# A change to a kernel

A Trainium2 kernel in Tile for eight cores. Each change is traced through the code before it is run; then its result is given, and at the end why.

## The inputs

From the reference program:

~~~python
kernel_name = 'mk_xattn_ffn_d1_seqx_r8_9e6e47'
~~~

The reference program's inputs, by name, type and shape, before any split over the cores:

~~~text
x: bfloat16 [16, 128, 256]
fside_S2_0: bfloat16 [128]
ctx_2048: bfloat16 [16, 128, 256]
L0_xattn_k: bfloat16 [16, 256]
L0_ffn_Wg: bfloat16 [16, 256]
L0_ffn_W1: bfloat16 [16, 176, 256]
L0_ffn_W3: bfloat16 [16, 176, 256]
L0_ffn_W2: bfloat16 [16, 256, 176]
L0_ffn_Ws1: bfloat16 [352, 256]
L0_ffn_Ws3: bfloat16 [352, 256]
L0_ffn_Ws2: bfloat16 [256, 352]
~~~

## The kernel

This version passes the check below.

~~~python
import concourse.bass as bass
from concourse import mybir
from concourse.libnrt import (
    PhysicalAddress,
    get_dma_mask_from_physical,
    logical_to_physical_core_id,
)
AX = ("core_a", "core_b", "hbm")
BF = mybir.dt.bfloat16
F32 = mybir.dt.float32
ALU = mybir.AluOpType
ACTF = mybir.ActivationFunctionType
X = mybir.AxisListType.X
GROUPS = [list(range(8))]
NK = 22
def input_shard_spec():
    return {
        "x": (None, AX, None),
        "ctx_2048": (None, AX, None),
        "fside_S2_0": (AX,),
        "L0_xattn_k": (AX, None),
    }
def kernel(tc, ins, outs):
    nc = tc.nc
    out = outs[0]
    V, S, G, PE, SP = nc.vector, nc.scalar, nc.gpsimd, nc.tensor, nc.sync
    x, ctx = ins["x"], ins["ctx_2048"]
    kpad = nc.dram_tensor("kpad", [512], BF)
    pid = SP.partition_id()
    with tc.sbuf_pool(name="w", bufs=1) as wp, tc.sbuf_pool(
        name="s", bufs=2
    ) as sp, tc.psum_pool(name="ps", bufs=1) as pp, tc.manual_schedule():
        HH = [1, 0]
        dum = wp.tile([128, 512], BF, name="dum")
        V.memset(dum[:], 0.0)
        xt = wp.tile([128, 2, 256], BF, name="xt")
        ct = wp.tile([128, 2, 256], BF, name="ct")
        skip = wp.tile([128, 2], BF, name="skip")
        Hk = wp.tile([128, 2, 256], BF, name="Hk")
        def tok(src, o):
            h = HH[o]
            return src[:, 8 * h : 8 * h + 8, :].rearrange("b j d -> j b d")
        SP.dma_start(out=xt[:, 0, :], in_=tok(x, 0))
        S.dma_start(out=ct[:, 0, :], in_=tok(ctx, 0))
        SP.dma_start(out=xt[:, 1, :], in_=tok(x, 1))
        S.dma_start(out=ct[:, 1, :], in_=tok(ctx, 1))
        kin = ins["L0_xattn_k"][:, :]
        G.dma_start(
            out=Hk[:, 0, :],
            in_=bass.AP(tensor=kin.tensor, offset=129, ap=[[1, 128], [1, 256]]),
        )
        G.dma_start(
            out=kpad[:].rearrange("(r c) -> r c", r=2),
            in_=bass.AP(tensor=kin.tensor, offset=0, ap=[[0, 2], [1, 256]]),
        )
        Wg = wp.tile([16, 256], BF, name="Wg")
        WgT = wp.tile([128, 2, 16], BF, name="WgT")
        Ws1T = wp.tile([128, 2, 384], BF, name="Ws1T")
        Ws3T = wp.tile([128, 2, 384], BF, name="Ws3T")
        KP = [(0, 8), (8, 16), (16, 22)]
        W1T = [wp.tile([128, b - a, 2, 128], BF, name=f"W1T{a}") for a, b in KP]
        W3T = [wp.tile([128, b - a, 2, 128], BF, name=f"W3T{a}") for a, b in KP]
        W2n = wp.tile([128, 16, 2, 8, NK], BF, name="W2n")
        W2p = wp.tile([128, 2, 2, 11, 16, 8], BF, name="W2p")
        W2T = wp.tile([128, 2, 2, 11, 128], BF, name="W2T")
        Ws2n = wp.tile([128, 2, 384], BF, name="Ws2n")
        Ws2T = wp.tile([128, 2, 3, 128], BF, name="Ws2T")
        V.memset(Ws2n[:, :, 352:384], 0.0)
        V.memset(Ws1T[:, :, 352:384], 0.0)
        V.memset(Ws3T[:, :, 352:384], 0.0)
        w1 = ins["L0_ffn_W1"].rearrange("e (s k) d -> (e s) (k d)", k=NK)
        w3 = ins["L0_ffn_W3"].rearrange("e (s k) d -> (e s) (k d)", k=NK)
        fs = ins["fside_S2_0"][:]
        def w2n(eh, eng):
            eng.dma_start(
                out=W2n[:, 8 * eh : 8 * eh + 8].rearrange("p e t s k -> p e (t s k)"),
                in_=ins["L0_ffn_W2"][8 * eh : 8 * eh + 8].rearrange(
                    "e (p t) i -> p e (t i)", t=2
                ),
            )
        w2n(0, S)
        def skipap(o):
            return bass.AP(tensor=fs.tensor, offset=8 * HH[o], ap=[[1, 8], [0, 16], [1, 1]])
        with nc.allow_non_contiguous_dma(reason="256 skip values"):
            SP.dma_start(out=skip[:, 0:1], in_=skipap(0))
            SP.dma_start_transpose(out=Ws1T[:, :, 0:352], in_=ins["L0_ffn_Ws1"][:, :])
            SP.dma_start(out=skip[:, 1:2], in_=skipap(1))
        SP.dma_start(out=Wg[:], in_=ins["L0_ffn_Wg"][:, :])
        SP.dma_start(
            out=Hk[:, 1, :],
            in_=bass.AP(tensor=kpad[:].tensor, offset=129, ap=[[1, 128], [1, 256]]),
        )
        def ldx(W, w, q):
            a, b = KP[q]
            SP.dma_start_transpose(
                out=W[q][:].rearrange("p k c f -> p (k c) f"), in_=w[:, a * 256 : b * 256],
            )
        SP.dma_start_transpose(out=Ws3T[:, :, 0:352], in_=ins["L0_ffn_Ws3"][:, :])
        ldx(W1T, w1, 0)
        ldx(W3T, w3, 0)
        ldx(W1T, w1, 1)
        w2n(1, SP)
        ldx(W3T, w3, 1)
        SP.dma_start(
            out=Ws2n[:, :, 0:352],
            in_=ins["L0_ffn_Ws2"].rearrange("(p t) i -> p t i", t=2),
        )
        ldx(W1T, w1, 2)
        ldx(W3T, w3, 2)
        SP.dma_start_transpose(
            out=Ws2T[:].rearrange("p t k q -> p (t k) q"),
            in_=Ws2n[:].rearrange("p t i -> p (t i)"),
        )
        I = wp.tile([128, 128], BF, name="I")
        J = wp.tile([128, 128], BF, name="J")
        Mf = wp.tile([128, 16], F32, name="Mf")
        M = wp.tile([128, 2, 8, 16], BF, name="M")
        Sel = wp.tile([16, 16, 8], BF, name="Sel")
        tie = wp.tile([128, 2, 16], F32, name="tie")
        gm8 = wp.tile([128, 2, 8], F32, name="gm8")
        mhalf = wp.tile([128, 2], F32, name="mhalf")
        G.memset(I[:], 0.0)
        G.affine_select(
            out=I[:], in_=I[:], pattern=[[-1, 128]], compare_op=ALU.not_equal,
            fill=1.0, base=0, channel_multiplier=1,
        )
        G.memset(J[:], 0.0)
        G.affine_select(
            out=J[:], in_=J[:], pattern=[[1, 128]], compare_op=ALU.not_equal,
            fill=1.0, base=-127, channel_multiplier=1,
        )
        G.memset(mhalf[:], -0.5)
        V.memset(gm8[:], -1.0)
        V.tensor_reduce(
            out=Mf[:], in_=I[:].rearrange("p (j b) -> p b j", b=16), axis=X, op=ALU.add
        )
        pre = wp.tile([128, 1], F32, name="pre")
        S.activation(pre[:], gm8[:, 0, 0:1], ACTF.Silu)
        dps = pp.tile([128, 512], F32, name="dps", tag="tp")
        def spin(n):
            for _ in range(n):
                PE.matmul(dps[:], lhsT=dum[:, 0:128], rhs=dum[:], start=True, stop=True)
        T = wp.tile([128, 2, 256], BF, name="T")
        cT = wp.tile([128, 2, 2, 128], BF, name="cT")
        vT = wp.tile([128, 2, 2, 128], BF, name="vT")
        v = wp.tile([128, 2, 256], BF, name="v")
        cr = wp.tile([128, 2, 256], BF, name="cr")
        crT = wp.tile([128, 2, 2, 128], BF, name="crT")
        sk = wp.tile([128, 2], F32, name="sk")
        w = wp.tile([128, 2, 256], BF, name="wsk")
        ss = wp.tile([128, 2, 256], BF, name="ss")
        u = wp.tile([128, 2, 256], BF, name="u")
        kv = wp.tile([128, 2, 2, 8, 8, 16], BF, name="kv")
        P = wp.tile([128, 2, 2, 8, 8, 16], BF, name="P")
        xn = [pp.tile([128, 256], F32, name=f"xn{o}", tag=f"xn{o}") for o in range(2)]
        xs = wp.tile([128, 2, 256], F32, name="xs")
        hn = wp.tile([128, 2, 256], BF, name="hn")
        xnT = wp.tile([128, 2, 2, 128], BF, name="xnT")
        midb = pp.tile([128, 2, 256], F32, name="midb", tag="mid")
        turn = [0]
        def mid():
            turn[0] += 1
            return midb[:, turn[0] % 2, :]
        def tpt(tag="tp"):
            t = pp.tile([128, 2, 128], BF, name="tp" + tag, tag=tag, bufs=4 if tag == "au" else 1)
            return t[:]
        hkp = {}
        def hankmask(o):
            G.affine_select(
                out=Hk[:, o, 0:128], in_=Hk[:, o, 0:128], pattern=[[1, 128]],
                compare_op=ALU.is_ge, fill=0.0, base=-127, channel_multiplier=1,
            )
        def hankel(o):
            hkp[o] = mid()
            PE.matmul(hkp[o], lhsT=J[:], rhs=Hk[:, o, :], start=True, stop=True)
        def transp(dst, src, eng):
            tp = tpt("au")
            for c in range(2):
                PE.transpose(tp[:, c, :], src[:, c * 128 : (c + 1) * 128], I[:])
            if eng is S:
                S.copy(dst, tp)
            else:
                eng.tensor_copy(dst, tp)
        def norm(dst, src, mv, r):
            V.tensor_scalar(dst, src, mv[:, 0:1], r, op0=ALU.subtract, op1=ALU.mult)
        def mkkv(o, c, half=None, eng=V):
            n, lo = (8, 0) if half is None else (4, 4 * half)
            eng.tensor_tensor(
                kv[:, o, c, lo : lo + n],
                vT[:, o, c, lo * 16 : (lo + n) * 16].rearrange("p (i b) -> p i b", b=16)
                .unsqueeze(2).to_broadcast([128, n, 8, 16]),
                cT[:, o, c, :].rearrange("p (j b) -> p j b", b=16)
                .unsqueeze(1).to_broadcast([128, n, 8, 16]),
                op=ALU.mult,
            )
        def conv(o, lc, ih, tag="au"):
            y = pp.tile([128, 4, 8, 16], F32, name="y", tag=tag, bufs=4 if tag == "au" else 1)
            isl = slice(4 * ih, 4 * ih + 4)
            if lc == 0:
                PE.matmul(y[:], lhsT=T[:, o, 0:128], rhs=kv[:, o, 0, isl],
                          start=True, stop=True)
            else:
                PE.matmul(y[:], lhsT=T[:, o, 128:256], rhs=kv[:, o, 0, isl],
                          start=True, stop=False)
                PE.matmul(y[:], lhsT=T[:, o, 0:128], rhs=kv[:, o, 1, isl],
                          start=False, stop=True)
            return y
        def evac(y):
            yb = sp.tile([128, 4, 8, 16], BF, name="yb", bufs=3)
            S.copy(yb[:], y[:])
            return yb
        def mulx(o, lc, ih, yb):
            V.tensor_tensor(
                P[:, o, lc, 4 * ih : 4 * ih + 4],
                yb[:],
                crT[:, o, lc, 64 * ih : 64 * ih + 64]
                .rearrange("p (i b) -> p i b", b=16)
                .unsqueeze(2).to_broadcast([128, 4, 8, 16]),
                op=ALU.mult,
            )
        def xn0(o):
            PE.matmul(xn[o][:], lhsT=I[:], rhs=xt[:, o, :], start=True, stop=False,
                      skip_group_check=True)
        def summ(o, lc, stop):
            for i in (4, 5, 6, 7, 0, 1, 2, 3):
                PE.matmul(
                    xn[o][:, lc * 128 : (lc + 1) * 128],
                    lhsT=P[:, o, lc, i].rearrange("p j b -> p (j b)"),
                    rhs=I[:], start=False, stop=(stop and i == 3),
                    skip_group_check=True,
                )
        def skipsum(o):
            Sp = mid()
            PE.matmul(Sp, lhsT=M[:, o].rearrange("p j b -> p (j b)"), rhs=w[:, o, :],
                      start=True, stop=True)
            S.copy(ss[:, o, :], Sp)
        def mkU(o):
            V.tensor_tensor(u[:, o, :], ss[:, o, :], ct[:, o, :], op=ALU.mult)
        def addu(o, stop):
            PE.matmul(xn[o][:], lhsT=I[:], rhs=u[:, o, :], start=False, stop=stop,
                      skip_group_check=True)
        def w2perm(hf, t, eh):
            es = slice(8 * eh, 8 * eh + 8)
            G.tensor_copy(
                W2p[:, hf, t, :, es],
                W2n[:, es, t, :, 11 * hf : 11 * hf + 11].rearrange("p e s k -> p k e s"),
            )
        def w2load(hf):
            SP.dma_start_transpose(
                out=W2T[:, hf].rearrange("p t k q -> p (t k) q"),
                in_=W2p[:, hf].rearrange("p t k e s -> p (t k e s)"),
            )
        st = wp.tile([128, 2, 6], F32, name="st")
        mv = wp.tile([128, 2, 2], F32, name="mv")
        ve = wp.tile([128, 2], F32, name="ve")
        rr = wp.tile([128, 2], F32, name="rr")
        def ln1a(o):
            V.bn_stats(st[:, o, :], xt[:, o, :])
            V.bn_aggr(mv[:, o, :], st[:, o, :])
            V.tensor_scalar(v[:, o, :], xt[:, o, :], mv[:, o, 0:1], None, op0=ALU.subtract)
            V.tensor_scalar(ve[:, o : o + 1], mv[:, o, 1:2], 1e-5, None, op0=ALU.add)
        def rstd(o):
            G.tensor_tensor(rr[:, o : o + 1], ve[:, o : o + 1], mhalf[:, 0:1], op=ALU.pow)
        def skr(o):
            G.tensor_tensor(sk[:, o : o + 1], skip[:, o : o + 1], rr[:, o : o + 1], op=ALU.mult)
        def scaled(o):
            V.tensor_scalar(cr[:, o, :], ct[:, o, :], rr[:, o : o + 1], None, op0=ALU.mult)
        def skipmask(o):
            G.tensor_tensor(
                M[:, o], Mf[:].unsqueeze(1).to_broadcast([128, 8, 16]),
                sk[:, o : o + 1].unsqueeze(2).to_broadcast([128, 8, 16]), op=ALU.mult,
            )
        def skipw(o, eng=G):
            eng.tensor_tensor(w[:, o, :], v[:, o, :], ct[:, o, :], op=ALU.mult)
        spin(5)
        xn0(0)
        ln1a(0)
        transp(cT[:, 0], ct[:, 0, :], S)
        hankmask(0)
        hankel(0)
        rstd(0)
        transp(vT[:, 0], v[:, 0, :], S)
        S.copy(T[:, 0, :], hkp[0])
        ln1a(1)
        transp(cT[:, 1], ct[:, 1, :], S)
        transp(vT[:, 1], v[:, 1, :], S)
        skipw(0)
        skr(0)
        skipmask(0)
        rstd(1)
        mkkv(0, 0, 0)
        scaled(0)
        y00 = conv(0, 0, 0)
        mkkv(0, 0, 1)
        b00 = evac(y00)
        transp(crT[:, 0], cr[:, 0, :], S)
        y01 = conv(0, 0, 1)
        mkkv(0, 1)
        b01 = evac(y01)
        y10 = conv(0, 1, 0)
        y11 = conv(0, 1, 1, "tp")
        b10 = evac(y10)
        skipsum(0)
        xn0(1)
        mkkv(1, 0, eng=G)
        hankmask(1)
        skr(1)
        mulx(0, 0, 0, b00)
        scaled(1)
        mulx(0, 0, 1, b01)
        mulx(0, 1, 1, y11)
        mulx(0, 1, 0, b10)
        mkU(0)
        mkkv(1, 1)
        skipw(1, V)
        summ(0, 0, False)
        summ(0, 1, False)
        addu(0, True)
        hankel(1)
        S.copy(T[:, 1, :], hkp[1])
        wgp = tpt()[:, :, 0:16]
        for c in range(2):
            PE.transpose(wgp[:, c, :], Wg[:, c * 128 : (c + 1) * 128], I[0:16, 0:16])
        S.copy(WgT[:], wgp)
        z00, z01 = conv(1, 0, 0), conv(1, 0, 1)
        c00 = evac(z00)
        transp(crT[:, 1], cr[:, 1, :], S)
        c01 = evac(z01)
        skipmask(1)
        z10, z11 = conv(1, 1, 0), conv(1, 1, 1)
        c10 = evac(z10)
        skipsum(1)
        st2 = wp.tile([128, 2, 6], F32, name="st2")
        mv2 = wp.tile([128, 2, 2], F32, name="mv2")
        ve2 = wp.tile([128, 2], F32, name="ve2")
        rr2 = wp.tile([128, 2], F32, name="rr2")
        def ln2a(o):
            V.bn_stats(st2[:, o, :], xn[o][:])
            V.bn_aggr(mv2[:, o, :], st2[:, o, :])
            V.tensor_scalar(ve2[:, o : o + 1], mv2[:, o, 1:2], 1e-5, None, op0=ALU.add)
            G.tensor_tensor(rr2[:, o : o + 1], ve2[:, o : o + 1], mhalf[:, 0:1], op=ALU.pow)
        def ln2b(o):
            norm(hn[:, o, :], xn[o][:], mv2[:, o, :], rr2[:, o : o + 1])
        def xnt(o):
            tp = tpt()
            for c in range(2):
                PE.transpose(tp[:, c, :], hn[:, o, c * 128 : (c + 1) * 128], I[:])
            S.copy(xnT[:, :, o, :], tp)
        ln2a(0)
        mulx(1, 0, 0, c00)
        ln2b(0)
        xnt(0)
        mulx(1, 0, 1, c01)
        mulx(1, 1, 0, c10)
        mkU(1)
        mulx(1, 1, 1, z11)
        G.iota(tie[:], pattern=[[0, 2], [1, 16]], base=0, channel_multiplier=0,
               allow_small_or_imprecise_dtypes=True)
        G.tensor_scalar(tie[:], tie[:], -(2.0**-22), 1.0, op0=ALU.mult, op1=ALU.add)
        G.memset(Sel[:], 1.0)
        G.affine_select(
            out=Sel[:], in_=Sel[:], pattern=[[-1, 16], [0, 8]], compare_op=ALU.is_equal,
            fill=0.0, base=0, channel_multiplier=1,
        )
        H = wp.tile([128, NK + 3, 256], BF, name="H")
        xr = xnT[:].rearrange("p c h t -> p c (h t)")
        def piece(k):
            for q, (a, b) in enumerate(KP):
                if a <= k < b:
                    return q, k - a
        def up(dst, wt, toks):
            for c in range(2):
                PE.matmul(dst, lhsT=wt(c), rhs=xr[:, c, toks], start=(c == 0), stop=(c == 1))
        def r_up(ps, W, kk, toks):
            for s in range(2):
                q, kl = piece(2 * kk + s)
                up(ps[:, s, toks], lambda c: W[q][:, kl, c, :], toks)
        A, B, AB = slice(0, 128), slice(128, 256), slice(0, 256)
        def au(nm):
            return pp.tile([128, 2, 256], F32, name=nm, tag="au", bufs=4)
        def quarter(nm):
            t = au(nm)
            return t[:].rearrange("p a (b t) -> p (a b) t", b=2)
        def sh_half(toks):
            r = []
            for W in (Ws1T, Ws3T):
                ps = quarter("sh")
                for s in range(3):
                    up(ps[:, s, :], lambda c: W[:, c, 128 * s : 128 * s + 128], toks)
                r.append(ps[:, 0:3, :])
            return r
        def q0_half(k0, toks, mid_=None):
            r = []
            for W in (W1T[0], W3T[0]):
                ps = quarter("q0")
                for s in range(4):
                    up(ps[:, s, :], lambda c: W[:, k0 + s, c, :], toks)
                r.append(ps)
                if mid_:
                    mid_()
                    mid_ = None
            return r
        lg = mid()[:, 0:32].rearrange("p (o f) -> p o f", o=2)
        def logits(o):
            for c in range(2):
                PE.matmul(lg[:, o, :], lhsT=xnT[:, c, o, :], rhs=WgT[:, c, :],
                          start=(c == 0), stop=(c == 1))
        def act_half(ps, k0, n, toks, ev):
            a, b = ps
            g = sp.tile([128, 4, 128], BF, name="gh", bufs=3)
            S.activation(g[:, 0:n, :], a, ACTF.Silu)
            if ev:
                bb = sp.tile([128, 4, 128], BF, name="bh", bufs=3)
                S.copy(bb[:, 0:n, :], b)
                b = bb[:, 0:n, :]
            return lambda: V.tensor_tensor(H[:, k0 : k0 + n, toks], b, g[:, 0:n, :], op=ALU.mult)
        summ(1, 0, False)
        pA = sh_half(A)
        hA = act_half(pA, NK, 3, A, True)
        w2perm(0, 0, 0)
        w2perm(0, 1, 0)
        addu(1, False)
        summ(1, 1, True)
        ln2a(1)
        hA()
        pA = q0_half(0, A)
        logits(0)
        S.copy(xs[:, 0, :], xn[0][:])
        qA = act_half(pA, 0, 4, A, True)
        ln2b(1)
        pA = q0_half(4, A)
        xnt(1)
        S.copy(xs[:, 1, :], xn[1][:])
        rA = act_half(pA, 4, 4, A, True)
        logits(1)
        pB = sh_half(B)
        qB = q0_half(0, B)
        mx = wp.tile([128, 2], F32, name="mx")
        zz = wp.tile([128, 2, 16], F32, name="zz")
        e = wp.tile([128, 2, 16], F32, name="e")
        sm = wp.tile([128, 2], F32, name="sm")
        rs = wp.tile([128, 2], F32, name="rs")
        pn = wp.tile([128, 2, 16], F32, name="pn")
        mk = wp.tile([128, 2, 16], F32, name="mk")
        g8 = wp.tile([128, 2, 8], F32, name="g8")
        t8 = wp.tile([128, 2, 8], F32, name="t8")
        cw = wp.tile([128, 2, 16], BF, name="cw")
        th = wp.tile([128, 2, 16], F32, name="th")
        den = wp.tile([128, 2, 16], F32, name="den")
        cTk = wp.tile([16, 2, 128], BF, name="cTk")
        cb = wp.tile([128, 256], BF, name="cb")
        qA()
        V.tensor_reduce(out=mx[:], in_=lg, axis=X, op=ALU.max)
        V.tensor_tensor(zz[:], lg, mx[:].unsqueeze(2).to_broadcast([128, 2, 16]),
                        op=ALU.subtract)
        def bc4(t):
            return t.unsqueeze(2).to_broadcast([128, 2, 16])
        def gate1():
            V.tensor_scalar(den[:], th[:], -1.0, 1.0, op0=ALU.mult, op1=ALU.add)
        def gate2():
            V.reciprocal(den[:], den[:])
        def gate3():
            V.scalar_tensor_tensor(e[:], th[:], 1.0, den[:], op0=ALU.add, op1=ALU.mult)
            V.tensor_tensor(pn[:], e[:], tie[:], op=ALU.mult)
            V.tensor_reduce(out=sm[:], in_=e[:], axis=X, op=ALU.add)
        def gate4():
            V.tensor_reduce(
                out=gm8[:, :, 0:4], in_=pn[:].rearrange("p o (g s) -> p o g s", s=4),
                axis=X, op=ALU.max,
            )
            V.reciprocal(rs[:], sm[:])
            for o in range(2):
                V.max(out=g8[:, o, :], in_=gm8[:, o, :])
            V.tensor_tensor(pn[:], pn[:], bc4(rs[:]), op=ALU.mult)
        def gate5():
            for o in range(2):
                V.scalar_tensor_tensor(
                    mk[:, o].rearrange("p (g s) -> p g s", s=4),
                    gm8[:, o, 0:4].unsqueeze(2).to_broadcast([128, 4, 4]),
                    g8[:, o, 1:2],
                    pn[:, o].rearrange("p (g s) -> p g s", s=4),
                    op0=ALU.is_ge, op1=ALU.mult,
                )
            for o in range(2):
                V.max(out=t8[:, o, :], in_=mk[:, o])
        def gate6():
            for o in range(2):
                V.scalar_tensor_tensor(cw[:, o], mk[:, o], t8[:, o, 3:4], mk[:, o],
                                       op0=ALU.is_ge, op1=ALU.mult)
        S.activation(th[:], zz[:], ACTF.Tanh, scale=0.5)
        hB = act_half(pB, NK, 3, B, False)
        rA()
        gate1()
        gate2()
        hB()
        gate3()
        gate4()
        hB = act_half(qB, 0, 4, B, True)
        pB = q0_half(4, B)
        gate5()
        hB()
        gate6()
        hB = act_half(pB, 4, 4, B, True)
        hB()
        for hf, t, eh in ((1, 0, 0), (1, 1, 0), (0, 0, 1), (0, 1, 1), (1, 0, 1), (1, 1, 1)):
            w2perm(hf, t, eh)
            if t and eh:
                w2load(hf)
        def combine1():
            ctp = tpt()[0:16]
            for o in range(2):
                PE.transpose(ctp[:, o, :], cw[:, o], I[:])
            S.copy(cTk[:], ctp)
        def combine2():
            cbp = mid()
            PE.matmul(cbp, lhsT=Sel[:].rearrange("e f s -> e (f s)"),
                      rhs=cTk[:].rearrange("e o t -> e (o t)"), start=True, stop=True)
            S.copy(cb[:], cbp)
        def weigh(kk, eng=V):
            hp = H[:, 2 * kk : 2 * kk + 2, :]
            eng.tensor_tensor(hp, hp, cb[:].unsqueeze(1).to_broadcast([128, 2, 256]),
                            op=ALU.mult)
        for kk in range(4, NK // 2):
            a = au("a")
            r_up(a, W1T, kk, AB)
            if kk == 5:
                combine2()
            b = au("b")
            r_up(b, W3T, kk, AB)
            g = sp.tile([128, 2, 256], BF, name="g", bufs=3)
            S.activation(g[:], a[:], ACTF.Silu)
            if kk < 10:
                bb = sp.tile([128, 2, 256], BF, name="bb", bufs=3)
                S.copy(bb[:], b[:])
                b = bb
            V.tensor_tensor(H[:, 2 * kk : 2 * kk + 2, :], b[:], g[:], op=ALU.mult)
            if kk == 4:
                combine1()
            if kk == 5:
                for p in range(4):
                    weigh(p, G)
            for p in {7: (4,), 8: (5, 6), 9: (7,), 10: (8,)}.get(kk, ()):
                weigh(p)
        for p in range(9, NK // 2):
            weigh(p)
        op_ = [pp.tile([128, 256], F32, name=f"op{o}", tag=f"xn{o}") for o in range(2)]
        ot = wp.tile([128, 2, 256], BF, name="ot")
        NEAR, FAR = (0, 4), (4, 8)
        PARTS = [(0, (0, 8)), (1, NEAR), (1, FAR)]
        gath = [wp.tile([128, 8, 256], BF, name=f"gath{i}") for i in range(3)]
        def down(k, w2sel, o, first, last):
            PE.matmul(
                op_[o][:], lhsT=H[:, k, o * 128 : (o + 1) * 128],
                rhs=w2sel, start=first, stop=last,
            )
        for o in range(2):
            for hf in range(2):
                if hf == 0:
                    for s in range(3):
                        down(NK + s, Ws2T[:, :, s], o, s == 0, False)
                for k in range(11):
                    down(11 * hf + k, W2T[:, hf, :, k], o, False, hf == 1 and k == 10)
                if hf == 1:
                    V.tensor_tensor(
                        ot[:, o, :].rearrange("p (q t) -> p q t", t=2),
                        op_[o][:].rearrange("p (t q) -> p q t", t=2),
                        xs[:, o, :].rearrange("p (q t) -> p q t", t=2),
                        op=ALU.add,
                    )
        done = wp.tile([128, 2], BF, name="done")
        G.tensor_copy(done[:], W2T[:, 1, :, 10, 0])
        with tc.collective(
            replica_groups=GROUPS, shared_outs=[t[:] for t in gath] + [done[:]], sems=3,
        ) as cc:
            for o in range(2):
                h = HH[o]
                mine = [i for i, (po, _) in enumerate(PARTS) if po == o]
                for arm in tc.SwitchCoreId([mybir.EngineType.Pool], n=256):
                    r = arm.logical % 8
                    base = arm.logical - r
                    p0 = logical_to_physical_core_id(base, arm.node_id_4)
                    pa = PhysicalAddress.from_phys(p0, node_id=arm.node_id_4)
                    mask = get_dma_mask_from_physical(arm.pa.phys, p0)
                    if r == 0:
                        for i in mine:
                            lo, hi = PARTS[i][1]
                            tot = 0
                            for q in range(max(lo, 1), hi):
                                ph = logical_to_physical_core_id(base + q, arm.node_id_4)
                                tot += bin(get_dma_mask_from_physical(ph, p0)).count("1")
                            cc.wait_entry_barrier(synchronizes=[gath[i][:]])
                            cc.wait_inc(cc.sems[i], tot, acquire=[gath[i][:]])
                        continue
                    i = [i for i in mine if PARTS[i][1][0] <= r < PARTS[i][1][1]][0]
                    cc.remote_dma_fused([
                        bass.RemoteDMATransfer(
                            pieces=[
                                (
                                    [bass.Src(ot[16 * jj : 16 * jj + 16, o, :])],
                                    [bass.Dst(gath[i][16 * r : 16 * r + 16, jj, :],
                                              rid=pa.rid, pnc=pa.pnc,
                                              write_sem=cc.sems[i].sem)],
                                )
                                for jj in range(8)
                            ],
                            dma_engine_mask=mask,
                        )
                    ])
                ov = out.rearrange("b (r h j) d -> h r b j d", r=8, h=2)[h]
                SP.dma_start(
                    out=ov[0].rearrange("b j d -> j b d"), in_=ot[:, o, :],
                    cond=(pid == 0),
                )
                for i in mine:
                    lo, hi = max(PARTS[i][1][0], 1), PARTS[i][1][1]
                    SP.dma_start(
                        out=ov[lo:hi].rearrange("r b j d -> r b (j d)"),
                        in_=gath[i][16 * lo : 16 * hi].rearrange("p j d -> p (j d)"),
                        cond=(pid == 0),
                    )
~~~

## The check

Each version is built for the chip and then run in the instruction-level simulator with its race detector on. The run must end, and the outputs must be finite and agree with the reference within bounds. A version can fail by a data race, a semaphore race, a deadlock, NaN or inf, wrong values, a read of memory that it has not written, or a refusal by the build. The simulator fills memory that was never written with NaN and refuses most reads of bytes that still belong to an earlier tile. Tile gives a tile its slot at its first write; tiles of one tag take their slots in the order in which the code first writes them, while other ready work may be reordered; a deadlock over slots is found when the kernel is built.

## Change 1, to the kernel above

~~~diff
--- before.py
+++ after.py
@@ -31,6 +31,10 @@
         name="s", bufs=2
     ) as sp, tc.psum_pool(name="ps", bufs=1) as pp, tc.manual_schedule():
         HH = [1, 0]
+        gm8 = wp.tile([128, 2, 8], F32, name="gm8")
+        V.memset(gm8[:], -1.0)
+        pre = wp.tile([128, 1], F32, name="pre")
+        S.activation(pre[:], gm8[:, 0, 0:1], ACTF.Silu)
         dum = wp.tile([128, 512], BF, name="dum")
         V.memset(dum[:], 0.0)
         xt = wp.tile([128, 2, 256], BF, name="xt")
@@ -99,8 +103,8 @@
         ldx(W1T, w1, 0)
         ldx(W3T, w3, 0)
         ldx(W1T, w1, 1)
+        ldx(W3T, w3, 1)
         w2n(1, SP)
-        ldx(W3T, w3, 1)
         SP.dma_start(
             out=Ws2n[:, :, 0:352],
             in_=ins["L0_ffn_Ws2"].rearrange("(p t) i -> p t i", t=2),
@@ -117,7 +121,6 @@
         M = wp.tile([128, 2, 8, 16], BF, name="M")
         Sel = wp.tile([16, 16, 8], BF, name="Sel")
         tie = wp.tile([128, 2, 16], F32, name="tie")
-        gm8 = wp.tile([128, 2, 8], F32, name="gm8")
         mhalf = wp.tile([128, 2], F32, name="mhalf")
         G.memset(I[:], 0.0)
         G.affine_select(
@@ -130,12 +133,9 @@
             fill=1.0, base=-127, channel_multiplier=1,
         )
         G.memset(mhalf[:], -0.5)
-        V.memset(gm8[:], -1.0)
         V.tensor_reduce(
             out=Mf[:], in_=I[:].rearrange("p (j b) -> p b j", b=16), axis=X, op=ALU.add
         )
-        pre = wp.tile([128, 1], F32, name="pre")
-        S.activation(pre[:], gm8[:, 0, 0:1], ACTF.Silu)
         dps = pp.tile([128, 512], F32, name="dps", tag="tp")
         def spin(n):
             for _ in range(n):
@@ -277,9 +277,9 @@
         ln1a(0)
         transp(cT[:, 0], ct[:, 0, :], S)
         hankmask(0)
-        hankel(0)
         rstd(0)
         transp(vT[:, 0], v[:, 0, :], S)
+        hankel(0)
         S.copy(T[:, 0, :], hkp[0])
         ln1a(1)
         transp(cT[:, 1], ct[:, 1, :], S)
@@ -301,6 +301,7 @@
         y11 = conv(0, 1, 1, "tp")
         b10 = evac(y10)
         skipsum(0)
+        transp(crT[:, 1], cr[:, 1, :], S)
         xn0(1)
         mkkv(1, 0, eng=G)
         hankmask(1)
@@ -324,7 +325,6 @@
         S.copy(WgT[:], wgp)
         z00, z01 = conv(1, 0, 0), conv(1, 0, 1)
         c00 = evac(z00)
-        transp(crT[:, 1], cr[:, 1, :], S)
         c01 = evac(z01)
         skipmask(1)
         z10, z11 = conv(1, 1, 0), conv(1, 1, 1)
@@ -524,6 +524,8 @@
             a = au("a")
             r_up(a, W1T, kk, AB)
             if kk == 5:
+                combine1()
+            if kk == 6:
                 combine2()
             b = au("b")
             r_up(b, W3T, kk, AB)
@@ -534,9 +536,7 @@
                 S.copy(bb[:], b[:])
                 b = bb
             V.tensor_tensor(H[:, 2 * kk : 2 * kk + 2, :], b[:], g[:], op=ALU.mult)
-            if kk == 4:
-                combine1()
-            if kk == 5:
+            if kk == 6:
                 for p in range(4):
                     weigh(p, G)
             for p in {7: (4,), 8: (5, 6), 9: (7,), 10: (8,)}.get(kk, ()):
~~~

### Trace

1. Hunks in the diff's order.
   - `gm8`, its memset to -1.0, `pre` and the Silu warm-up move to the front, ahead of `dum`. Pool `wp`, bufs=1, same shapes.
   - `ldx(W3T, w3, 1)` and `w2n(1, SP)` trade places on the SP queue. Buffers `W3T[1]` and `W2n[:, 8:16]`.
   - `hankel(0)` moves after `rstd(0)` and `transp(vT[:, 0], ...)`. PSUM tags `mid` and `au`.
   - `transp(crT[:, 1], cr[:, 1, :], S)` moves from after `c00 = evac(z00)` up to just after `skipsum(0)`. Buffers `cr`, `crT`, tag `au`.
   - `combine1()` moves from the end of trip kk=4 into trip kk=5 after `r_up(a, ...)`. `combine2()` and the four `weigh(p, G)` calls move from kk=5 to kk=6. Buffers `cTk`, `cb`, `H`, tags `tp` and `mid`.

2. Is `gm8` still written before `S.activation(pre[:], gm8[:, 0, 0:1], ACTF.Silu)`? `V.memset(gm8[:], -1.0)` stands on the line above and covers all 16 values per partition. Later, `gate4` overwrites only `gm8[:, :, 0:4]`, leaving -1.0 in 4..7 as before. Both tiles keep their size, so the space total is unchanged.

3. SP swap: could something read `W2n[:, 8:16]` or `W3T[1]` ahead of its load? The first `w2perm` with eh=1 comes after the gating code. The first `r_up` on piece 1 is kk=4 (k=8, 9). Both trail the loads in code order, and the dependency on each tile is tracked. `Ws2n` is loaded by a separate DMA that follows either way. Nothing turns on the order of these two.

4. `hankel(0)`: it reads `J` and `Hk[:, 0, :]`. `hankmask(0)` still precedes it, and `S.copy(T[:, 0, :], hkp[0])` still follows. It remains the first call of `mid()`, so turn 1 selects half 1; `skipsum(0)` takes turn 2, half 0, then `hankel(1)` turn 3. The sequence of halves is unaltered. `vT[:, 0]` needs `v[:, 0]`, written by `ln1a(0)` earlier.

5. `crT` hunk. The moved call expands to `PE.transpose(tp[:, c, :], src[:, c * 128 : (c + 1) * 128], I[:])` for c=0, 1 with `src = cr[:, 1, :]`, so columns 0..127 and 128..255 of half o=1 are read. Who writes them? Only `scaled(o)` writes `cr`: `V.tensor_scalar(cr[:, o, :], ct[:, o, :], rr[:, o : o + 1], ...)`.

6. The order of the code around it is now: `scaled(0)`; `transp(crT[:, 0], cr[:, 0, :], S)`; ...; `skipsum(0)`; `transp(crT[:, 1], ...)`; `xn0(1)`; `mkkv(1, 0, eng=G)`; `hankmask(1)`; `skr(1)`; `mulx(0, 0, 0, b00)`; `scaled(1)`. At the transpose, only `cr[:, 0, :]` has a writer. The bytes of o=1 get their first write five calls later.

7. Could dependency tracking put `scaled(1)` first? The tracking goes by access history in traced order. At the transpose no earlier write to `cr[:, 1]` exists, so no read-after-write edge forms. `scaled(1)`, traced afterwards, gets a write-after-read edge behind the transpose. The order is thus enforced in the wrong direction, on every schedule.

8. Could the bytes hold something else valid? `cr` is a `wp` tile with bufs=1 and a name of its own; no earlier tile or DMA fills its second half. The memory is never written, which the simulator holds as NaN. All 128 partitions by 256 columns of that half are affected. `S.copy(dst, tp)` would carry it to `crT[:, 1]`, then `mulx(1, ...)` to `P[:, 1]`, `summ(1, ...)` to `xn[1]`, and on to the output. No later line rewrites `crT[:, 1]`, since the old call is deleted.

9. Slots of tag `au` (4): cT0, vT0, cT1, vT1, y00, crT0, y01, y10, crT1, z00, z01, z10, z11. The ninth takes the slot of y00, whose reader `evac(y00)` is already issued. No cycle appears.

10. Gate hunk: `combine1` needs `cw`, written in `gate6` before the loop. `cTk` is written in kk=5 and read by `combine2` in kk=6. `cb` is written there before `weigh(0..3, G)` in kk=6; `weigh(4)` follows in kk=7. H pairs 0..3 are weighed once each, and 9 and 10 after the loop. The `tp` slot is free after `xnt(1)`'s copy. This hunk holds.

11. Weighing: one fault, certain on every schedule, met early. The transpose reads `cr[:, 1, :]` before `scaled(1)` has written it. Its first form is the read of never-written memory; NaN in the output would be the consequence of that same read. The forecast is a failure as an uninitialised read, with NaN as the nearest alternative label.

Verdict before the run: it reads memory that it has not written, or goes out of bounds (chance of passing: 2 in 100).

### Result

The version produced NaN or inf.

~~~text
concourse.bass_interp.WorkerFailure: Worker process crashed during simulation: 1 (exit code 1), 2 (exit code 1), 3 (exit code 1), 4 (exit code 1), 5 (exit code 1), 6 (exit code 1), 7 (exit code 1), 8 (exit code 1)
Worker 1 raised bass_rust.NonfiniteError: tpau_261 has 32768 nan elements, 100%
(The other workers' errors are in this exception's `raised`, and on stderr.)
~~~

## Trying a fix

Step 6 found it: `transp(crT[:, 1], cr[:, 1, :], S)` stands before `scaled(1)`. The message's `tpau_261` is its `au` tile: 128 × 2 × 128 = 32768 elements, all NaN. The transpose must follow `scaled(1)`; directly behind it still precedes `z00`, as the change intended.

~~~diff
--- before.py
+++ after.py
@@ -302,5 +302,4 @@
         b10 = evac(y10)
         skipsum(0)
-        transp(crT[:, 1], cr[:, 1, :], S)
         xn0(1)
         mkkv(1, 0, eng=G)
@@ -309,4 +308,5 @@
         mulx(0, 0, 0, b00)
         scaled(1)
+        transp(crT[:, 1], cr[:, 1, :], S)
         mulx(0, 0, 1, b01)
         mulx(0, 1, 1, y11)
~~~

The transpose now reads `cr[:, 1]` after its only writer, so `crT[:, 1]` is finite before `mulx(1, ...)`. `scaled(1)` needs `rstd(1)` and `mulx(0, 0, 0, b00)`, both earlier. The tile stays ninth under `au`, and `evac(y00)` is already issued, so no slot cycle arises. No space is added. The moved gate calls could hide a second fault, but their order reads sound. Chance of passing: 93 in 100.

The patched version passed the check.

The run confirms that the order of `transp` behind `scaled(1)` was the fault and that no second one shows; the patched version was not run on a chip. The patch cures it. It gives up the place directly behind `skipsum(0)`, but the call still precedes `z00`; moving `scaled(1)` up ahead of the call should serve too, though that was not run. The forecast's "needs ... `mulx(0, 0, 0, b00)`" is false: `scaled(1)` uses nothing of it and only follows it on the Vector queue.

## Why change 1 failed

A dependency traced in code order ties a read only to writes that stand before it; a writer that stands later gives the read nothing to wait for. With the check's rule that memory never written holds NaN, this decides the case. Before the change the call stood after `scaled(1)`, and that order protected it.

A chip would be harmed too (not run): whatever bytes that half of `cr` then held would enter `crT[:, 1]`, which no later line rewrites, and `mulx(1, ...)` would carry them into the output.

The trace in hindsight. The cause was right, but the form of failure was not. Steps 5 to 8 decided the cause.

Step 11 is false in "Its first form is the read of never-written memory": the run reported non-finite values in a PSUM tile, whereas step 11 expected NaN in the output, as a consequence.

Step 6 is false in "five calls later": `xn0(1)`, `mkkv`, `hankmask(1)`, `skr(1)` and `mulx` are five calls between, so `scaled(1)` is the sixth call after the transpose.

Step 2 is false in "stands on the line above", though harmlessly: the line that makes `pre` stands between the memset and the activation.

The message settles that the NaN reaches the transposed tile. The path beyond it in step 8 was not run. The other hunks stand unchanged in the patched version, which passed; that supports steps 2, 3, 4 and 10, though no run tested a hunk alone. No step relied on left-out lines.

To carry over. When a read of a tile, or of a part of one, is moved earlier, find the calls that write the bytes it reads and check that they still stand before the read. Unwritten bytes may be reported as NaN in the first tile that receives them.
